# A change to a kernel

A Trainium2 kernel in raw Bass. Each change is traced through the code before it is run; then its result is given, and at the end why.

## The inputs

From the reference program:

~~~python
kernel_name = 'mk_gnn_resnorm_d2_gnn_r8_0d7f06'
~~~

The reference program's inputs, by name, type and shape:

~~~text
x: float32 [12500, 128]
src: int32 [212500]
dst: int32 [212500]
edge_attr_128: float32 [212500, 128]
L0_gnn_WQ: float32 [128, 128]
L0_gnn_WK: float32 [128, 128]
L0_gnn_WV: float32 [128, 128]
L0_gnn_WE: float32 [128, 128]
L0_gnn_bn_gamma: float32 [128]
L0_gnn_bn_beta: float32 [128]
L1_gnn_W: float32 [128, 128]
L1_gnn_att_src: float32 [128]
L1_gnn_att_dst: float32 [128]
L1_gnn_bias_gat: float32 [128]
L1_gnn_W1: float32 [128, 128]
L1_gnn_b1: float32 [128]
L1_gnn_g1: float32 [128]
L1_gnn_be1: float32 [128]
L1_gnn_W2: float32 [128, 128]
L1_gnn_b2: float32 [128]
L1_gnn_g2: float32 [128]
L1_gnn_be2: float32 [128]
~~~

## The kernel

This version passes the check below. Parts that the changes do not touch are left out, as marked.

~~~python
from contextlib import ExitStack
import concourse.bass as bass
from concourse import mybir
F32 = mybir.dt.float32
I32 = mybir.dt.int32
ALU = mybir.AluOpType
ACT = mybir.ActivationFunctionType
AX = mybir.AxisListType.X
P = 128
D = 128
H = 8
DH = D // H
N = 12500
E = 212500
G = 512
NG = -(-N // G)
NP = NG * G
T = G // P
CE = 512
K = CE // P
U = 4
NC = -(-(-(-E // CE)) // U) * U
CR = 104
CJ = NC // CR
W = 64
SG = N // NG
ROW1 = 132
LAST = E - (NC - 1) * CE
# ... lines 29 to 34 stand in the diff
CLIP = 5.0
assert NG * SG == N and CR * CJ == NC and LAST % K == 0 and NG % 2 == 1
WQ, WK, WV, WE, W1G, WM1, WM2 = range(7)
(GAMMA0, BETA0, ASRC, ADST, BGAT, B1, G1, BE1, B2, G2, BE2) = range(11)
class Steps:
    def __init__(self, eng, sem, start=0):
        self.eng, self.sem, self.start, self.n = eng, sem, start, 0
    def ordered(self, ins):
        self.n += 1
        ins.then_inc(self.sem, 1)
# ... lines 45 to 50 stand in the diff
        body(turn * 2 + 1, 1)
    body(NG - 1, 0)
def over_chunks(eng, body, last):
    with eng.Fori(0, last // U - 1) as turn:
        for u in range(U):
            body(turn * U + u, u, False)
    for u in range(U):
        body(last - U + u, u, True)
def at(i, n):
    return bass.ds(i * n, n)
# ... lines 61 to 63 left out
def before(i, slot, each, slots):
    return (i - slot) * (each // slots)
def landed(i, slot, each, slots):
    return before(i, slot, each, slots) + each
# ... lines 68 to 95 left out
def prologue(nc, m, dst_rows, dst_cols, weights, vectors):
    with ExitStack() as ctx:
        sem = lambda name: ctx.enter_context(nc.semaphore(name))
# ... lines 99 to 157 left out
def project(nc, m, x):
    with ExitStack() as ctx:
        sem = lambda name: ctx.enter_context(nc.semaphore(name))
# ... lines 161 to 163 left out
        stored = [sem(f"qkv_stored{s}") for s in range(2)]
        turned, copied, kept = sem("x_turned"), sem("xt_copied"), sem("xt_kept")
        projected, q_out, kv_out = sem("projected"), sem("q_out"), sem("kv_out")
        xn = sb("xn", [P, 2, T, D])
        xt = sb("xt", [P, 2, G])
        q = sb("q", [P, 2, T, D])
        kv = sb("kv", [P, 2, T, 2 * D])
        ps_xt = ps("ps_xt", [P, 2, G])
        ps_qkv = ps("ps_qkv", [P, T, G])
        xg = x.rearrange("(g k p) d -> g p k d", k=T, p=P)
        qg = m["q_table"].rearrange("(g k p) d -> g p k d", k=T, p=P)
        kvg = m["kv_table"].rearrange("(g k p) d -> g p k d", k=T, p=P)
        wqkv = m["w"][:, WQ:WV + 1, :].rearrange("p a d -> p (a d)")
# ... lines 177 to 231 stand in the diff
    with ExitStack() as ctx:
        sem = lambda name: ctx.enter_context(nc.semaphore(name))
        sb = lambda name, shape, dt=F32: ctx.enter_context(nc.sbuf_tensor(name, shape, dt))
        ps = lambda name, shape: ctx.enter_context(nc.psum_tensor(name, shape, F32))
        passed = sem("passed0")
        src_in = [sem(f"src_in{u}") for u in range(U)]
        edge_in = [sem(f"edge_in{u}") for u in range(U)]
        kv_in = [sem(f"kv_in{u}") for u in range(U)]
        hot_ready, turned, copied = sem("hot_ready"), sem("edges_turned"), sem("edges_copied")
        spread, gated, scored = sem("spread"), sem("gated"), sem("scored")
        weighed, valued, summed, added = sem("weighed"), sem("valued"), sem("summed"), sem("added")
# ... lines 243 to 252 left out
        pex = sb("pex", [P, 2, K, D])
        ps_eat = ps("ps_eat", [P, CE])
        ps_hott = ps("ps_hott", [P, CE])
        ps_eh = ps("ps_eh", [P, 2, K, D])
        ps_q = ps("ps_q", [P, 2, K, D])
        ps_sum = ps("ps_sum", [P, 2, CE])
        src_c = src.rearrange("(c p k) -> c p k", p=P, k=K)
        ea_c = edges[0:(NC - 1) * CE].rearrange("(c p k) d -> c p (k d)", p=P, k=K)
        ea_last = edges[(NC - 1) * CE:E].rearrange("(p k) d -> p (k d)", k=K)
        block = ctx.enter_context(nc.Block())
        acc = m["acc"]
        @block.sync
        def _(sp):
            def load_src(c, u):
                sp.dma_start(idx[:, u], row(src_c, c)).then_inc(src_in[u], 16)
            def load_edges(c, u, last=False):
                if last:
                    sp.dma_start(ea[0:LAST // K, u].rearrange("p k d -> p (k d)"), ea_last).then_inc(edge_in[u], 16)
                else:
                    sp.dma_start(ea[:, u].rearrange("p k d -> p (k d)"),
                                 row(ea_c, c)).then_inc(edge_in[u], 16)
            def load_window(c, u):
                base = sp.value_load(m["base_row"][0:1, bass.ds(c, 1)], min_val=0, max_val=N - 1)
                sp.dma_start(qw[:, u], m["q_table"][bass.ds(base, W), :]).then_inc(edge_in[u], 16)
            for u in range(U):
                load_src(u, u)
            for u in range(U):
                load_edges(u, u)
                load_window(u, u)
# ... lines 282 to 288 stand in the diff
            over_chunks(sp, body, NC - U)
        @block.gpsimd
        def _(pool):
            def gather(c, u):
                pool.wait_ge(src_in[u], landed(c, u, 16, U))
                alone(pool, passed)
                for k in range(K):
                    nc.gpsimd.indirect_dma_start(
                        out=kv[:, u, k], out_offset=None, in_=m["kv_table"],
                        in_offset=bass.IndirectOffsetOnAxis(ap=idx[:, u, k:k + 1], axis=0)).then_inc(kv_in[u], 16)
# ... lines 299 to 313 stand in the diff
                    mm = nc.tensor.transpose(ps_hott[0:W, at(k, P)], hot[:, u, k], m["ident"][:])
# ... lines 315 to 323 stand in the diff
                    mm = nc.tensor.matmul(ps_eh[:, b, k], eat[:, b, at(k, P)], m["w"][:, WE], start=True, stop=True)
                mm.then_inc(spread, 1)
            def sum_up(c, u):
                b = u % 2
                pe.wait_ge(valued, c + 1)
                for k in range(K):
                    nc.tensor.matmul(ps_sum[:, b, 0:W], kv[:, u, k, D:2 * D], hot[:, u, k], start=(k == 0), stop=(k == K - 1))
                for k in range(K):
                    mm = nc.tensor.matmul(ps_sum[:, b, W:2 * W], pex[:, b, k], hot[:, u, k],
                                          start=(k == 0), stop=(k == K - 1))
                mm.then_inc(summed, 1)
            turn(0, 0)
            turn(1, 1)
            spread_out(0, 0, True)
            def body(c, u, peeled):
                if not (peeled and c + 2 >= NC):
                    turn(c + 2, (u + 2) % U)
                if not (peeled and c + 1 >= NC):
                    spread_out(c + 1, (u + 1) % U)
                sum_up(c, u)
# ... lines 344 to 361 stand in the diff
            copy_out(1, 1, True)
            weigh(0, 0, True)
            def body(c, u, peeled):
                if not (peeled and c + 2 >= NC):
                    copy_out(c + 2, (u + 2) % U)
                if not (peeled and c + 1 >= NC):
                    weigh(c + 1, (u + 1) % U)
# ... lines 369 to 374 stand in the diff
                                        .unsqueeze(2).to_broadcast([P, K, W]),
                                        m["iota"][:].unsqueeze(1).to_broadcast([P, K, W]),
                                        ALU.is_equal).then_inc(hot_ready, 1)
# ... lines 378 to 390 stand in the diff
                nc.vector.tensor_scalar(score[:, b], score[:, b], CLIP, -CLIP, ALU.min, ALU.max).then_inc(scored, 1)
            def value(c, u):
                b = u % 2
                dve.wait_ge(weighed, c + 1)
                values = kv[:, u, :, D:2 * D]
                nc.vector.tensor_tensor(values, values, pex[:, b], ALU.mult).then_inc(valued, 1)
            def add_up(c, u):
# ... lines 398 to 405 stand in the diff
            nc.vector.memset(acc[:, 1], 0.0).then_inc(clear, 1)
            dve.wait_ge(clear, 2)
            one_hot(0, 0)
            one_hot(1, 1)
            attend(0, 0)
            value(0, 0)
            def body(c, u, peeled):
                if not (peeled and c + 2 >= NC):
                    one_hot(c + 2, (u + 2) % U)
                if not (peeled and c + 1 >= NC):
# ... lines 416 to 436 left out
def nodes0(nc, m):
    with ExitStack() as ctx:
        sem = lambda name: ctx.enter_context(nc.semaphore(name))
# ... lines 440 to 445 left out
        hn_ready, y_ready, y_turned = sem("hn_ready"), sem("y_ready"), sem("y_turned")
        ln_step, ln_ready, x1_ready = sem("ln_step"), sem("ln_ready"), sem("x1_ready")
        x1_turned, x1t_ready, multiplied = sem("x1_turned"), sem("x1t_ready"), sem("multiplied")
        row_ready, logit_read = sem("row_ready"), sem("logit_read")
        taken, kept = sem("taken"), sem("max_kept")
        x1t_out = [sem(f"x1t_out{s}") for s in range(2)]
        row_out = [sem(f"row_out{s}") for s in range(2)]
        acc, vec, w = m["acc"], m["vec"], m["w"]
        stats = sb("bn_slices", [P, NG, 6])
# ... lines 455 to 466 left out
        xl = sb("xl", [P, 2, T, ROW1])
        ad = sb("ad", [1, 2, G])
        logit = sb("logit", [P, G])
        ps_y = ps("ps_y", [P, T, D])
        ps_x1t = ps("ps_x1t", [P, G])
        ps_xl = ps("ps_xl", [P, T, 2 * D])
        ps_xlt = ps("ps_xlt", [P, G])
        ps_logit = ps("ps_logit", [P, G])
        ps_ad = ps("ps_ad", [P, G])
        table = m["xl_table"].rearrange("(g k p) d -> g p k d", k=T, p=P)
# ... lines 477 to 492 stand in the diff
            nc.gpsimd.memset(acc[:, 1], 1.0).then_inc(ones_set, 1)
# ... lines 494 to 505 stand in the diff
            def turn_x1(g):
                pe.wait_ge(x1_ready, g + 1)
                for k in range(T):
                    mm = nc.tensor.transpose(ps_x1t[:, at(k, P)], x1[:, k], m["ident"][:])
# ... lines 510 to 517 stand in the diff
                for k in range(T):
                    mm = nc.tensor.matmul(ps_xl[:, k, 0:ROW1], x1t[:, s, at(k, P)], waug[:], start=True, stop=True)
                mm.then_inc(multiplied, 1)
            turn_y(0, 0)
            def body(g, s, last=False):
                turn_x1(g)
                if not last:
                    turn_y(g + 1, 1 - s)
                multiply(g, s)
            with pe.Fori(0, NG // 2) as turn:
                body(turn * 2, 0)
                body(turn * 2 + 1, 1)
# ... lines 530 to 535 stand in the diff
            nc.scalar.activation(dev[:], mv[:, 1:2], ACT.Sqrt, bias=m["eps"][:]).then_inc(bn_dev, 1)
            act.wait_ge(scale_ready, 1)
            def deviation(g):
# ... lines 539 to 560 stand in the diff
            batch_norm(1, 1)
            deviation(0)
            layer_norm(0, 0)
            def body(g, s, last=False, last_but_one=False):
                keep_x1t(g, s)
                if not (last or last_but_one):
                    batch_norm(g + 2, s)
                if not last:
                    deviation(g + 1)
                rows_out(g, s)
                if not last:
                    layer_norm(g + 1, 1 - s)
            with act.Fori(0, (NG - 3) // 2) as turn:
                body(turn * 2, 0)
                body(turn * 2 + 1, 1)
            body(NG - 3, 0)
            body(NG - 2, 1, last_but_one=True)
# ... lines 578 to 583 stand in the diff
                weight = y[:, 0]
                do(nc.vector.tensor_scalar(weight, acc[:, 1, at(g, G)], ATTN_EPS, None, ALU.add))
                do(nc.vector.reciprocal(weight, weight))
                do(nc.vector.tensor_tensor(part, part, weight, ALU.mult))
                do(nc.vector.tensor_tensor(part, part, acc[:, 2, at(g, G)], ALU.add))
                do(nc.vector.bn_stats(stats[:, bass.ds(g, 1)].rearrange("p a s -> p (a s)"), acc[:, 0, at(g, SG)]))
            do = Steps(dve, h_step, NG * 5).ordered
            nc.vector.bn_aggr(mv[:], stats[:].rearrange("p g s -> p (g s)")).then_inc(bn_var, 1)
            dve.wait_ge(bn_dev, 1)
            batch_norm_scale(nc, do, mv[:], dev[:], scale[:], shift[:],
# ... lines 594 to 601 left out
            def add_x(g, s):
                dve.wait_ge(hn_ready, g + 1)
                nc.vector.tensor_tensor(y[:, s], hn[:, s], acc[:, 2, at(g, G)], ALU.add).then_inc(y_ready, 1)
            def moments(g):
                dve.wait_ge(y_turned, g + 1)
                layer_norm_moments(nc, Steps(dve, ln_step, g * 2).ordered, lambda: alone(dve, passed), ps_y, lst, lmv).then_inc(ln_var, 1)
            def statistics(g, s):
                dve.wait_ge(ln_dev, g + 1)
                layer_norm_scale(nc, Steps(dve, ln_step, g * 2 + 1).ordered, lmv, ldev[:], lsc[:, s],
                                 lsh[:, s]).then_inc(ln_ready, 1)
# ... lines 612 to 621 stand in the diff
            moments(0)
            statistics(0, 0)
            def body(g, s, last=False, last_but_one=False):
                if not (last or last_but_one):
                    add_x(g + 2, s)
                if not last:
                    moments(g + 1)
                take(g)
                if not last:
                    statistics(g + 1, 1 - s)
            with dve.Fori(0, (NG - 3) // 2) as turn:
                body(turn * 2, 0)
                body(turn * 2 + 1, 1)
# ... lines 635 to 641 stand in the diff
        sb = lambda name, shape, dt=F32: ctx.enter_context(nc.sbuf_tensor(name, shape, dt))
        ps = lambda name, shape: ctx.enter_context(nc.psum_tensor(name, shape, F32))
        passed, passed_pe = sem("passed1"), sem("passed1_pe")
        src_in = [sem(f"src1_in{u}") for u in range(U)]
        ad_in = [sem(f"ad_in{u}") for u in range(U)]
        xl_in = [sem(f"xl_in{u}") for u in range(U)]
        logit_step, largest, turned, column = sem("logit_step"), sem("largest"), sem("max_turned"), sem("max_column")
        spread, max_step, shifted = sem("max_spread"), sem("max_step"), sem("shifted")
        weighed, summed, rescaled, added, set_up = sem("weighed1"), sem("summed1"), sem("rescaled"), sem("added1"), sem("set_up")
        idx = sb("idx1", [P, U, K], I32)
# ... lines 652 to 657 left out
        col = sb("col", [W, 2])
        newm = sb("newm", [P, 2, W])
        drop = sb("drop", [P, 2, W])
        fade = sb("fade", [P, 2, W])
        pw = sb("pw", [P, 2, K, W])
        ps_top = ps("ps_top", [P, 2, G])
        ps_max = ps("ps_max", [P, 2, G])
        ps_sum = ps("ps_sum1", [P, 2, CE])
        src_c = src.rearrange("(c p k) -> c p k", p=P, k=K)
        block = ctx.enter_context(nc.Block())
        acc = m["acc"]
        @block.sync
        def _(sp):
            def load_src(c, u):
                sp.dma_start(idx[:, u], row(src_c, c)).then_inc(src_in[u], 16)
            def load_window(c, u):
                base = sp.value_load(m["base_row"][0:1, bass.ds(c, 1)], min_val=0, max_val=N - 1)
                sp.dma_start(adw[:, u], m["ad_row"][bass.ds(base, W)].partition_broadcast(P)).then_inc(ad_in[u], 16)
            for u in range(U):
                load_src(u, u)
            for u in range(U):
                load_window(u, u)
            def body(c, u, peeled):
                sp.wait_ge(largest, c + 1)
                load_window(c + U, u)
                sp.wait_ge(xl_in[u], landed(c, u, 16 * K, U))
                load_src(c + U, u)
            over_chunks(sp, body, NC - U)
        @block.gpsimd
        def _(pool):
            def gather(c, u):
                pool.wait_ge(src_in[u], landed(c, u, 16, U))
                alone(pool, passed)
                for k in range(K):
                    nc.gpsimd.indirect_dma_start(
                        out=xg[:, u, k], out_offset=None, in_=m["xl_table"],
                        in_offset=bass.IndirectOffsetOnAxis(ap=idx[:, u, k:k + 1], axis=0)).then_inc(xl_in[u], 16)
# ... lines 695 to 705 stand in the diff
                nc.tensor.transpose(ps_top[0:W, u % 2, 0:P], top[:, u % 2], m["ident"][:]).then_inc(turned, 1)
            def spread_max(c, u):
                pe.wait_ge(column, c + 1)
                nc.tensor.matmul(ps_max[:, u % 2, 0:W], col[:, u % 2:u % 2 + 1].to_broadcast([W, P]),
# ... lines 710 to 716 stand in the diff
                    mm = nc.tensor.matmul(ps_sum[:, b, W:2 * W], ones[:], pw[:, b, k], start=(k == 0), stop=(k == K - 1))
                mm.then_inc(summed, 1)
            turn_top(0, 0)
            spread_max(0, 0)
            turn_top(1, 1)
            def body(c, u, peeled):
                if not (peeled and c + 1 >= NC):
                    spread_max(c + 1, (u + 1) % U)
                sum_up(c, u)
                if not (peeled and c + 2 >= NC):
                    turn_top(c + 2, (u + 2) % U)
# ... lines 728 to 738 stand in the diff
            def body(c, u, peeled):
                if not (peeled and c + 1 >= NC):
                    weigh(c + 1, (u + 1) % U)
            over_chunks(act, body, NC)
        @block.vector
        def _(dve):
            nc.vector.memset(ones[:], 1.0).then_inc(set_up, 1)
            dve.wait_ge(set_up, 1)
            def logits(c, u, first=False):
                b = u % 2
                do = Steps(dve, logit_step, c * 4).ordered
                t = lg[:, b]
# ... lines 751 to 757 stand in the diff
                do(nc.vector.tensor_tensor(off[:], m["dst_local"][:, bass.ds(c, 1), :].rearrange("p a k -> p (a k)")
                                           .unsqueeze(2).to_broadcast([P, K, W]),
                                           m["iota"][:].unsqueeze(1).to_broadcast([P, K, W]), ALU.not_equal))
                do(nc.vector.scalar_tensor_tensor(t, off[:], MASKED, t, ALU.mult, ALU.add))
                nc.vector.tensor_reduce(top[:, b], t.rearrange("p k w -> p w k"), AX, ALU.max).then_inc(largest, 1)
            def max_column(c, u):
                b = u % 2
                dve.wait_ge(turned, c + 1)
                nc.vector.tensor_reduce(col[:, b:b + 1], ps_top[0:W, b, 0:P], AX, ALU.max).then_inc(column, 1)
            def shift(c, u):
                b = u % 2
                base = dve.value_load(m["base_row"][0:1, bass.ds(c, 1)], min_val=0, max_val=N - 1)
                running = acc[:, 2, bass.ds(base, W)]
                do = Steps(dve, max_step, c * 3).ordered
                dve.wait_ge(spread, c + 1)
                do(nc.vector.tensor_tensor(newm[:, b], running, ps_max[:, b, 0:W], ALU.max))
                do(nc.vector.tensor_tensor(drop[:, b], running, newm[:, b], ALU.subtract))
                do(nc.vector.tensor_tensor(running, running, newm[:, b], ALU.max))
                nc.vector.tensor_tensor(lg[:, b], lg[:, b], newm[:, b].unsqueeze(1).to_broadcast([P, K, W]),
                                        ALU.subtract).then_inc(shifted, 1)
            def add_up(c, u):
# ... lines 779 to 789 stand in the diff
            logits(0, 0, True)
            max_column(0, 0)
            shift(0, 0)
            logits(1, 1, True)
            def body(c, u, peeled):
                if not (peeled and c + 1 >= NC):
                    max_column(c + 1, (u + 1) % U)
                if not (peeled and c + 2 >= NC):
                    logits(c + 2, (u + 2) % U)
                if not (peeled and c + 1 >= NC):
# ... lines 800 to 802 left out
def nodes1(nc, m, out):
    with ExitStack() as ctx:
        sem = lambda name: ctx.enter_context(nc.semaphore(name))
# ... lines 806 to 810 left out
        lin = [sem("lin0"), sem("lin1")]
        lin_out = [sem("lin_out0"), sem("lin_out1")]
# ... lines 813 to 818 left out
        out_stored = [sem(f"out_stored{s}") for s in range(2)]
        h_ready, y_ready, y_turned = sem("h_ready1"), sem("y_ready1"), sem("y_turned1")
        ln_step, ln_ready, normed = sem("ln_step1"), sem("ln_ready1"), sem("normed1")
# ... lines 822 to 824 left out
        y = sb("y_b", [P, 2, G])
        xo = sb("xo", [P, 2, T, D])
        stats = sb("bn_slices1", [P, NG, 6])
        mv = sb("mv1", [P, 2, 2])
        scale, shift, dev = sb("scale1", [P, 2]), sb("shift1", [P, 2]), sb("dev1", [P, 2])
        lst, lmv = sb("lst1", [P, T, 6]), sb("lmv1", [P, T, 2])
        lsc, lsh, ldev = sb("lsc1", [P, 2, T]), sb("lsh1", [P, 2, T]), sb("ldev1", [P, T])
        ps_lin = ps("ps_lin", [P, 2, 512])
        ps_y = ps("ps_y1", [P, 2, T, D])
        out_g = out.rearrange("(g k p) d -> g p k d", k=T, p=P)
# ... lines 835 to 849 stand in the diff
                body(turn * 2 + 1, 1)
# ... lines 851 to 879 stand in the diff
                act.wait_ge(bn_var, layer + 1)
                nc.scalar.activation(dev[:, layer:layer + 1], mv[:, layer, 1:2], ACT.Sqrt,
                                     bias=m["eps"][:]).then_inc(bn_dev, 1)
            over_groups(act, lambda g, s: bias_out(0, g, s))
# ... lines 884 to 890 stand in the diff
            over_groups(act, hidden)
# ... lines 892 to 905 stand in the diff
                last.then_inc(normed, 1)
            last_relu(0, 0)
            def body(g, s):
                last_relu(g + 1, 1 - s)
                normalise(g, s)
            with act.Fori(0, NG // 2) as turn:
                body(turn * 2, 0)
                body(turn * 2 + 1, 1)
# ... lines 914 to 919 stand in the diff
                do(nc.vector.tensor_scalar(part, acc[:, 1, at(g, SG)], SM_EPS, None, ALU.add))
                do(nc.vector.reciprocal(part, part))
# ... lines 922 to 928 stand in the diff
                dve.wait_ge(stat[layer], NG)
                nc.vector.bn_aggr(mv[:, layer], stats[:].rearrange("p g s -> p (g s)")).then_inc(bn_var, 1)
                dve.wait_ge(bn_dev, layer + 1)
                batch_norm_scale(nc, Steps(dve, bn_step, 3 * layer).ordered,
                                 mv[:, layer], dev[:, layer:layer + 1], scale[:, layer:layer + 1], shift[:, layer:layer + 1],
                                 vec[:, G1 + 3 * layer:G1 + 3 * layer + 1],
# ... lines 935 to 941 stand in the diff
                first(turn * 2, 0)
                first(turn * 2 + 1, 1)
            slice_stats(0, NG - 1)
            scales(0)
            over_groups(dve, lambda g, s: slice_stats(1, g))
            scales(1)
# ... lines 948 to 956 stand in the diff
                layer_norm_scale(nc, do, lmv, ldev[:], lsc[:, s], lsh[:, s]).then_inc(ln_ready, 1)
            over_groups(dve, body)
_WEIGHTS = ["L0_gnn_WQ", "L0_gnn_WK", "L0_gnn_WV", "L0_gnn_WE", "L1_gnn_W", "L1_gnn_W1", "L1_gnn_W2"]
_VECTORS = ["L0_gnn_bn_gamma", "L0_gnn_bn_beta", "L1_gnn_att_src", "L1_gnn_att_dst", "L1_gnn_bias_gat", "L1_gnn_b1",
            "L1_gnn_g1", "L1_gnn_be1", "L1_gnn_b2", "L1_gnn_g2", "L1_gnn_be2"]
def kernel(**inputs):
    import numpy as np
    import concourse.bacc as bacc
    from concourse.bass_utils import run_bass_kernel_spmd
# ... lines 966 to 983 left out
~~~

## The check

Each version is built for the chip and then run in the instruction-level simulator with its race detector on. The run must end, and the outputs must be finite and agree with the reference within bounds. A version can fail by a data race, a semaphore race, a deadlock, NaN or inf, wrong values, a read of memory that it has not written, or a refusal by the build. The simulator fills memory that was never written with NaN and refuses most reads of bytes that still belong to an earlier tile. The race detector takes semaphore waits and drains, with what follows from them, as order. Queue order serves between TensorE's matmuls and transposes, except in the row-tile case below; on another engine it does not order a compute instruction's write after an earlier compute instruction's read, whatever the distance. It also counts as data races, when nothing orders them, two engines on one PSUM bank and 32-partition quadrant, reads included; two matmuls from different row tiles of one tiling mode into one bank and quadrant; and two Pool instructions in which different Q7 cores both read or both write the same 16 partitions, the cores being counted from each operand's start partition. A wait on an engine's compute instruction covers its earlier compute instructions. Most reads of SBUF or PSUM bytes last written under another tensor's name are refused, padding included.

## Change 1, to the kernel above

~~~diff
--- before.py
+++ after.py
@@ -29,6 +29,8 @@
 FAR = 1.0e6
 MASKED = -1.0e30
 NORM_EPS = 1e-5
+LEAD = 1
+DMA_LEAD = 16
 ATTN_EPS = 1e-6
 SM_EPS = 1e-16
 SLOPE = 0.2
@@ -45,6 +47,9 @@
         self.eng.wait_ge(self.sem, self.start + self.n)
 def alone(eng, passed):
     eng.sem_inc(passed, 1)
+def lead(eng, sems, by):
+    for sem in sems:
+        eng.sem_inc(sem, by)
 def over_groups(eng, body):
     with eng.Fori(0, NG // 2) as turn:
         body(turn * 2, 0)
@@ -177,55 +182,59 @@
         block = ctx.enter_context(nc.Block())
         @block.sync
         def _(sp):
+            lead(sp, [*stored], DMA_LEAD)
             for s in range(2):
                 sp.dma_start(xn[:, s], xg[s]).then_inc(x_in[s], 16)
             def body(g, s, ahead):
                 if ahead:
                     sp.wait_ge(turned, g + 1)
                     sp.dma_start(xn[:, s], row(xg, g + 2)).then_inc(x_in[s], 16)
-                sp.wait_ge(q_out, g + 1)
+                sp.wait_ge(q_out, g + 1 + LEAD)
                 sp.dma_start(row(qg, g), q[:, s]).then_inc(stored[s], 16)
-                sp.wait_ge(kv_out, g + 1)
+                sp.wait_ge(kv_out, g + 1 + LEAD)
                 sp.dma_start(row(kvg, g), kv[:, s]).then_inc(stored[s], 16)
             with sp.Fori(0, (NG - 3) // 2) as turn:
                 body(turn * 2, 0, True)
                 body(turn * 2 + 1, 1, True)
             for g in range(NG - 3, NG):
                 body(g, g % 2, g + 2 < NG)
-            sp.wait_ge(stored[0], 32 * (NG // 2 + 1))
-            sp.wait_ge(stored[1], 32 * (NG // 2))
+            sp.wait_ge(stored[0], 32 * (NG // 2 + 1) + DMA_LEAD)
+            sp.wait_ge(stored[1], 32 * (NG // 2) + DMA_LEAD)
         @block.tensor
         def _(pe):
+            lead(pe, [projected], LEAD)
             def body(g, s):
                 pe.wait_ge(x_in[s], landed(g, s, 16, 2))
-                pe.wait_ge(kept, g)
+                pe.wait_ge(kept, g + LEAD)
                 for k in range(T):
                     mm = nc.tensor.transpose(ps_xt[:, s, at(k, P)], xn[:, s, k], m["ident"][:])
                 mm.then_inc(turned, 1)
                 pe.wait_ge(copied, g + 1)
-                pe.wait_ge(kv_out, g)
-                pe.wait_ge(q_out, g)
+                pe.wait_ge(kv_out, g + LEAD)
+                pe.wait_ge(q_out, g + LEAD)
                 for k in range(T):
                     mm = nc.tensor.matmul(ps_qkv[:, k, 0:3 * D], xt[:, s, at(k, P)], wqkv, start=True, stop=True)
                 mm.then_inc(projected, 1)
             over_groups(pe, body)
         @block.scalar
         def _(act):
+            lead(act, [q_out], LEAD)
             def body(g, s):
                 act.wait_ge(turned, g + 1)
-                act.wait_ge(projected, g)
+                act.wait_ge(projected, g + LEAD)
                 nc.scalar.copy(xt[:, s], ps_xt[:, s]).then_inc(copied, 1)
-                act.wait_ge(projected, g + 1)
-                act.wait_ge(stored[s], before(g, s, 32, 2))
+                act.wait_ge(projected, g + 1 + LEAD)
+                act.wait_ge(stored[s], before(g, s, 32, 2) + DMA_LEAD)
                 nc.scalar.mul(q[:, s], ps_qkv[:, :, 0:D], DH ** -0.5).then_inc(q_out, 1)
             over_groups(act, body)
         @block.vector
         def _(dve):
+            lead(dve, [kept, kv_out], LEAD)
             def body(g, s):
                 dve.wait_ge(copied, g + 1)
                 nc.vector.tensor_copy(m["acc"][:, 2, at(g, G)], ps_xt[:, s]).then_inc(kept, 1)
-                dve.wait_ge(q_out, g + 1)
-                dve.wait_ge(stored[s], before(g, s, 32, 2))
+                dve.wait_ge(q_out, g + 1 + LEAD)
+                dve.wait_ge(stored[s], before(g, s, 32, 2) + DMA_LEAD)
                 nc.vector.tensor_copy(kv[:, s], ps_qkv[:, :, D:3 * D]).then_inc(kv_out, 1)
             over_groups(dve, body)
 def edges0(nc, m, src, edges):
@@ -282,7 +291,7 @@
             def body(c, u, peeled):
                 sp.wait_ge(turned, c + 1)
                 load_edges(c + U, u, peeled and c + U == NC - 1)
-                sp.wait_ge(spread, c + 1)
+                sp.wait_ge(spread, c + 1 + LEAD)
                 load_window(c + U, u)
                 sp.wait_ge(kv_in[u], landed(c, u, 16 * K, U))
                 load_src(c + U, u)
@@ -299,15 +308,16 @@
             for u in range(U):
                 gather(u, u)
             def body(c, u, peeled):
-                pool.wait_ge(summed, c + 1)
+                pool.wait_ge(summed, c + 1 + LEAD)
                 gather(c + U, u)
             over_chunks(pool, body, NC - U)
         @block.tensor
         def _(pe):
+            lead(pe, [spread, summed], LEAD)
             def turn(c, u):
                 pe.wait_ge(edge_in[u], landed(c, u, 32, U))
                 pe.wait_ge(hot_ready, c + 1)
-                pe.wait_ge(copied, c)
+                pe.wait_ge(copied, c + LEAD)
                 for k in range(K):
                     nc.tensor.transpose(ps_eat[:, at(k, P)], ea[:, u, k], m["ident"][:])
                 for k in range(K):
@@ -315,9 +325,9 @@
                 mm.then_inc(turned, 1)
             def spread_out(c, u, first=False):
                 b = u % 2
-                pe.wait_ge(copied, c + 1)
+                pe.wait_ge(copied, c + 1 + LEAD)
                 if not first:
-                    pe.wait_ge(gated, c - 1)
+                    pe.wait_ge(gated, c - 1 + LEAD)
                 for k in range(K):
                     nc.tensor.matmul(ps_q[:, b, k], hott[:, b, at(k, P)], qw[:, u], start=True, stop=True)
                 for k in range(K):
@@ -344,18 +354,19 @@
             over_chunks(pe, body, NC)
         @block.scalar
         def _(act):
+            lead(act, [copied], LEAD)
             def copy_out(c, u, first=False):
                 b = u % 2
                 act.wait_ge(turned, c + 1)
                 if not first:
-                    act.wait_ge(spread, c - 1)
+                    act.wait_ge(spread, c - 1 + LEAD)
                 nc.scalar.copy(eat[:, b], ps_eat[:])
                 nc.scalar.copy(hott[:, b], ps_hott[0:W, :]).then_inc(copied, 1)
             def weigh(c, u, first=False):
                 b = u % 2
                 act.wait_ge(scored, c + 1)
                 if not first:
-                    act.wait_ge(summed, c - 1)
+                    act.wait_ge(summed, c - 1 + LEAD)
                 nc.scalar.activation(pex[:, b].rearrange("p k (h d) -> p (k h) d", d=DH),
                                      score[:, b].unsqueeze(2).to_broadcast([P, K * H, DH]), ACT.Exp).then_inc(weighed, 1)
             copy_out(0, 0, True)
@@ -369,6 +380,7 @@
             over_chunks(act, body, NC)
         @block.vector
         def _(dve):
+            lead(dve, [gated, added], LEAD)
             def one_hot(c, u):
                 nc.vector.tensor_tensor(hot[:, u],
                                         m["dst_local"][:, bass.ds(c, 1), :].rearrange("p a k -> p (a k)")
@@ -378,13 +390,13 @@
             def attend(c, u):
                 b = u % 2
                 flat = lambda v: v.rearrange("p k d -> p (k d)")
-                dve.wait_ge(spread, c + 1)
+                dve.wait_ge(spread, c + 1 + LEAD)
                 dve.wait_ge(kv_in[u], landed(c, u, 16 * K, U))
                 nc.vector.tensor_tensor(prod[:].rearrange("p (k d) -> p k d", d=D), ps_q[:, b],
                                         kv[:, u, :, 0:D], ALU.mult).then_inc(mult, 1)
                 dve.wait_ge(mult, c * 2 + 1)
                 nc.vector.tensor_tensor(prod[:], prod[:], flat(ps_eh[:, b]), ALU.mult).then_inc(gated, 1)
-                dve.wait_ge(gated, c + 1)
+                dve.wait_ge(gated, c + 1 + LEAD)
                 nc.vector.tensor_reduce(score[:, b], prod[:].rearrange("p (h d) -> p h d", d=DH), AX,
                                         ALU.add).then_inc(mult, 1)
                 dve.wait_ge(mult, c * 2 + 2)
@@ -398,8 +410,8 @@
                 b = u % 2
                 base = dve.value_load(m["base_row"][0:1, bass.ds(c, 1)], min_val=0, max_val=N - 1)
                 window = acc[:, 0:2, bass.ds(base, W)]
-                dve.wait_ge(summed, c + 1)
-                dve.wait_ge(added, c)
+                dve.wait_ge(summed, c + 1 + LEAD)
+                dve.wait_ge(added, c + LEAD)
                 nc.vector.tensor_tensor(window, window, ps_sum[:, b, 0:2 * W].rearrange("p (a w) -> p a w", w=W),
                                         ALU.add).then_inc(added, 1)
             nc.vector.memset(acc[:, 0], 0.0).then_inc(clear, 1)
@@ -477,16 +489,17 @@
         block = ctx.enter_context(nc.Block())
         @block.sync
         def _(sp):
+            lead(sp, [*x1t_out, *row_out], DMA_LEAD)
             def body(g, s):
                 sp.wait_ge(x1t_ready, g + 1)
                 sp.dma_start(m["x1t_table"][:, at(g, G)], x1t[:, s]).then_inc(x1t_out[s], 16)
-                sp.wait_ge(row_ready, g + 1)
+                sp.wait_ge(row_ready, g + 1 + LEAD)
                 sp.dma_start(row(table, g), xl[:, s]).then_inc(row_out[s], 16)
                 sp.dma_start(m["ad_row"][at(g, G)].unsqueeze(0), ad[:, s]).then_inc(row_out[s], 16)
             over_groups(sp, body)
             for s in range(2):
-                sp.wait_ge(x1t_out[s], 16 * ((NG + 1 - s) // 2))
-                sp.wait_ge(row_out[s], 32 * ((NG + 1 - s) // 2))
+                sp.wait_ge(x1t_out[s], 16 * ((NG + 1 - s) // 2) + DMA_LEAD)
+                sp.wait_ge(row_out[s], 32 * ((NG + 1 - s) // 2) + DMA_LEAD)
         @block.gpsimd
         def _(pool):
             pool.wait_ge(scale_ready, 1)
@@ -494,12 +507,13 @@
             pool.wait_ge(ones_set, 1)
         @block.tensor
         def _(pe):
+            lead(pe, [x1_turned], LEAD)
             nc.tensor.transpose(ps_x1t[:, 0:D], w[:, W1G], m["ident"][:]).then_inc(wt_turned, 1)
             pe.wait_ge(wt_copied, 1)
             nc.tensor.matmul(ps_ad[:, 0:2], w1gt[:], vec[:, ASRC:ADST + 1], start=True, stop=True).then_inc(wa_made, 1)
             pe.wait_ge(wa_ready, 1)
             def turn_y(g, s):
-                pe.wait_ge(y_ready, g + 1)
+                pe.wait_ge(y_ready, g + 1 + LEAD)
                 for k in range(T):
                     mm = nc.tensor.transpose(ps_y[:, k], y[:, s, at(k, P)], m["ident"][:])
                 mm.then_inc(y_turned, 1)
@@ -510,8 +524,8 @@
                 mm.then_inc(x1_turned, 1)
             def multiply(g, s):
                 pe.wait_ge(x1t_ready, g + 1)
-                pe.wait_ge(row_ready, g)
-                pe.wait_ge(taken, 2 * g)
+                pe.wait_ge(row_ready, g + LEAD)
+                pe.wait_ge(taken, 2 * g + LEAD)
                 nc.tensor.matmul(ps_xlt[:], w[:, W1G], x1t[:, s], start=True, stop=True)
                 nc.tensor.matmul(ps_logit[:], wa_both[:], x1t[:, s], start=True, stop=True)
                 nc.tensor.matmul(ps_ad[0:1, :], wa[:, 1:2], x1t[:, s], start=True, stop=True)
@@ -530,6 +544,7 @@
             body(NG - 1, 0, True)
         @block.scalar
         def _(act):
+            lead(act, [row_ready], LEAD)
             act.wait_ge(wt_turned, 1)
             nc.scalar.copy(w1gt[:], ps_x1t[:, 0:D]).then_inc(wt_copied, 1)
             act.wait_ge(bn_var, 1)
@@ -539,22 +554,22 @@
                 act.wait_ge(ln_var, g + 1)
                 nc.scalar.activation(ldev[:], lmv[:, :, 1], ACT.Sqrt, bias=m["eps"][:]).then_inc(ln_dev, 1)
             def batch_norm(g, s):
-                act.wait_ge(y_ready, g - 1)
+                act.wait_ge(y_ready, g - 1 + LEAD)
                 nc.scalar.activation(hn[:, s], acc[:, 0, at(g, G)], ACT.Identity, bias=shift[:], scale=scale[:]).then_inc(hn_ready, 1)
             def layer_norm(g, s):
                 act.wait_ge(ln_ready, g + 1)
-                act.wait_ge(x1_turned, g)
+                act.wait_ge(x1_turned, g + LEAD)
                 for k in range(T):
                     last = nc.scalar.activation(x1[:, k], ps_y[:, k], ACT.Identity, bias=lsh[:, s, k:k + 1],
                                                 scale=lsc[:, s, k:k + 1])
                 last.then_inc(x1_ready, 1)
             def keep_x1t(g, s):
-                act.wait_ge(x1_turned, g + 1)
-                act.wait_ge(x1t_out[s], before(g, s, 16, 2))
+                act.wait_ge(x1_turned, g + 1 + LEAD)
+                act.wait_ge(x1t_out[s], before(g, s, 16, 2) + DMA_LEAD)
                 nc.scalar.copy(x1t[:, s], ps_x1t[:]).then_inc(x1t_ready, 1)
             def rows_out(g, s):
                 act.wait_ge(multiplied, g + 1)
-                act.wait_ge(row_out[s], before(g, s, 32, 2))
+                act.wait_ge(row_out[s], before(g, s, 32, 2) + DMA_LEAD)
                 nc.scalar.copy(xl[:, s], ps_xl[:, :, 0:ROW1])
                 nc.scalar.copy(ad[:, s], ps_ad[0:1, :]).then_inc(row_ready, 1)
             nc.scalar.activation(hn[:, 0], acc[:, 0, 0:G], ACT.Identity, bias=shift[:], scale=scale[:]).then_inc(hn_ready, 1)
@@ -578,6 +593,7 @@
             body(NG - 1, 0, last=True)
         @block.vector
         def _(dve):
+            lead(dve, [taken, y_ready, kept], LEAD)
             with dve.Fori(0, NG, 1) as g:
                 do = Steps(dve, h_step, g * 5).ordered
                 part = acc[:, 0, at(g, G)]
@@ -612,10 +628,10 @@
             def take(g):
                 dve.wait_ge(multiplied, g + 1)
                 dve.wait_ge(hn_ready, g + 1)
-                dve.wait_ge(kept, g)
+                dve.wait_ge(kept, g + LEAD)
                 nc.vector.tensor_copy(acc[:, 0, at(g, G)], ps_xlt[:]).then_inc(taken, 1)
                 nc.vector.tensor_copy(logit[:], ps_logit[:]).then_inc(taken, 1)
-                dve.wait_ge(taken, 2 * g + 2)
+                dve.wait_ge(taken, 2 * g + 2 + LEAD)
                 nc.vector.scalar_tensor_tensor(acc[:, 2, at(g, G)], logit[:], SLOPE, logit[:], ALU.mult, ALU.max).then_inc(kept, 1)
             add_x(0, 0)
             add_x(1, 1)
@@ -635,7 +651,7 @@
             body(NG - 3, 0)
             body(NG - 2, 1, last_but_one=True)
             body(NG - 1, 0, last=True)
-            dve.wait_ge(kept, NG)
+            dve.wait_ge(kept, NG + LEAD)
 def edges1(nc, m, src):
     with ExitStack() as ctx:
         sem = lambda name: ctx.enter_context(nc.semaphore(name))
@@ -695,11 +711,12 @@
             for u in range(U):
                 gather(u, u)
             def body(c, u, peeled):
-                pool.wait_ge(summed, c + 1)
+                pool.wait_ge(summed, c + 1 + LEAD)
                 gather(c + U, u)
             over_chunks(pool, body, NC - U)
         @block.tensor
         def _(pe):
+            lead(pe, [summed], LEAD)
             def turn_top(c, u):
                 pe.wait_ge(largest, c + 1)
                 alone(pe, passed_pe)
@@ -710,7 +727,7 @@
                                  m["ident"][0:W, 0:W], start=True, stop=True).then_inc(spread, 1)
             def sum_up(c, u):
                 b = u % 2
-                pe.wait_ge(weighed, c + 1)
+                pe.wait_ge(weighed, c + 1 + LEAD)
                 for k in range(K):
                     nc.tensor.matmul(ps_sum[:, b, 0:W], xg[:, u, k, 0:D], pw[:, b, k], start=(k == 0), stop=(k == K - 1))
                 for k in range(K):
@@ -728,11 +745,12 @@
             over_chunks(pe, body, NC)
         @block.scalar
         def _(act):
+            lead(act, [weighed], LEAD)
             def weigh(c, u, first=False):
                 b = u % 2
                 act.wait_ge(shifted, c + 1)
                 if not first:
-                    act.wait_ge(summed, c - 1)
+                    act.wait_ge(summed, c - 1 + LEAD)
                 nc.scalar.activation(fade[:, b], drop[:, b], ACT.Exp)
                 nc.scalar.activation(pw[:, b], lg[:, b], ACT.Exp).then_inc(weighed, 1)
             weigh(0, 0, True)
@@ -751,7 +769,7 @@
                 dve.wait_ge(ad_in[u], landed(c, u, 16, U))
                 dve.wait_ge(xl_in[u], landed(c, u, 16 * K, U))
                 if not first:
-                    dve.wait_ge(weighed, c - 1)
+                    dve.wait_ge(weighed, c - 1 + LEAD)
                 do(nc.vector.tensor_tensor(t, xg[:, u, :, D:D + 1].to_broadcast([P, K, W]),
                                            adw[:, u].unsqueeze(1).to_broadcast([P, K, W]), ALU.add))
                 do(nc.vector.scalar_tensor_tensor(t, t, SLOPE, t, ALU.mult, ALU.max))
@@ -779,11 +797,11 @@
                 b = u % 2
                 base = dve.value_load(m["base_row"][0:1, bass.ds(c, 1)], min_val=0, max_val=N - 1)
                 window = acc[:, 0:2, bass.ds(base, W)]
-                dve.wait_ge(weighed, c + 1)
+                dve.wait_ge(weighed, c + 1 + LEAD)
                 nc.vector.tensor_tensor(window, window, fade[:, b].unsqueeze(1).to_broadcast([P, 2, W]),
                                         ALU.mult).then_inc(rescaled, 1)
                 dve.wait_ge(rescaled, c + 1)
-                dve.wait_ge(summed, c + 1)
+                dve.wait_ge(summed, c + 1 + LEAD)
                 nc.vector.tensor_tensor(window, window, ps_sum[:, b, 0:2 * W].rearrange("p (a w) -> p a w", w=W),
                                         ALU.add).then_inc(added, 1)
                 dve.wait_ge(added, c + 1)
@@ -835,15 +853,16 @@
         block = ctx.enter_context(nc.Block())
         @block.sync
         def _(sp):
+            lead(sp, [*out_stored], DMA_LEAD)
             def load(g, s):
                 sp.dma_start(x1t[:, s], m["x1t_table"][:, at(g, G)]).then_inc(x1_in[s], 16)
             load(0, 0)
             load(1, 1)
             def body(g, s, ahead=True):
                 if ahead:
-                    sp.wait_ge(y_ready, g + 1)
+                    sp.wait_ge(y_ready, g + 1 + LEAD)
                     load(g + 2, s)
-                sp.wait_ge(normed, g + 1)
+                sp.wait_ge(normed, g + 1 + LEAD)
                 sp.dma_start(row(out_g, g), xo[:, s]).then_inc(out_stored[s], 16)
             with sp.Fori(0, (NG - 3) // 2) as turn:
                 body(turn * 2, 0)
@@ -851,29 +870,31 @@
             for g in range(NG - 3, NG):
                 body(g, g % 2, g + 2 < NG)
             for s in range(2):
-                sp.wait_ge(out_stored[s], 16 * ((NG + 1 - s) // 2))
+                sp.wait_ge(out_stored[s], 16 * ((NG + 1 - s) // 2) + DMA_LEAD)
         @block.tensor
         def _(pe):
+            lead(pe, [*lin, y_turned], LEAD)
             def linear(layer):
                 def body(g, s):
                     pe.wait_ge(o_ready if layer == 0 else relu_ready, g + 1)
-                    pe.wait_ge(lin_out[layer], g)
+                    pe.wait_ge(lin_out[layer], g + LEAD)
                     nc.tensor.matmul(ps_lin[:, s, 0:SG], w[:, WM1 + layer], (o if layer == 0 else r)[:, s, 0:SG],
                                      start=True, stop=True).then_inc(lin[layer], 1)
                 over_groups(pe, body)
             linear(0)
             linear(1)
             def body(g, s):
-                pe.wait_ge(y_ready, g + 1)
-                pe.wait_ge(normed, g)
+                pe.wait_ge(y_ready, g + 1 + LEAD)
+                pe.wait_ge(normed, g + LEAD)
                 for k in range(T):
                     mm = nc.tensor.transpose(ps_y[:, s, k], y[:, s, at(k, P)], m["ident"][:])
                 mm.then_inc(y_turned, 1)
             over_groups(pe, body)
         @block.scalar
         def _(act):
+            lead(act, [*lin_out, normed], LEAD)
             def bias_out(layer, g, s):
-                act.wait_ge(lin[layer], g + 1)
+                act.wait_ge(lin[layer], g + 1 + LEAD)
                 nc.scalar.activation(acc[:, layer, at(g, SG)], ps_lin[:, s, 0:SG], ACT.Identity,
                                      bias=vec[:, B1 + 3 * layer:B1 + 3 * layer + 1]).then_inc(lin_out[layer], 1)
             def bn_deviation(layer):
@@ -884,7 +905,7 @@
             bn_deviation(0)
             act.wait_ge(scaled[0], 1)
             def hidden(g, s):
-                act.wait_ge(lin[1], g)
+                act.wait_ge(lin[1], g + LEAD)
                 nc.scalar.activation(r[:, s, 0:SG], acc[:, 0, at(g, SG)], ACT.Relu, bias=shift[:, 0:1],
                                      scale=scale[:, 0:1]).then_inc(relu_ready, 1)
                 bias_out(1, g, s)
@@ -892,14 +913,14 @@
             bn_deviation(1)
             act.wait_ge(scaled[1], 1)
             def last_relu(g, s):
-                act.wait_ge(y_ready, g)
+                act.wait_ge(y_ready, g + LEAD)
                 nc.scalar.activation(r[:, s], acc[:, 1, at(g, G)], ACT.Relu, bias=shift[:, 1:2],
                                      scale=scale[:, 1:2]).then_inc(h_ready, 1)
             def normalise(g, s):
                 act.wait_ge(ln_var, g + 1)
                 nc.scalar.activation(ldev[:], lmv[:, :, 1], ACT.Sqrt, bias=m["eps"][:]).then_inc(ln_dev, 1)
                 act.wait_ge(ln_ready, g + 1)
-                act.wait_ge(out_stored[s], before(g, s, 16, 2))
+                act.wait_ge(out_stored[s], before(g, s, 16, 2) + DMA_LEAD)
                 for k in range(T):
                     last = nc.scalar.activation(xo[:, s, k], ps_y[:, s, k], ACT.Identity, bias=lsh[:, s, k:k + 1],
                                                 scale=lsc[:, s, k:k + 1])
@@ -914,6 +935,7 @@
             normalise(NG - 1, 0)
         @block.vector
         def _(dve):
+            lead(dve, [y_ready], LEAD)
             def divide(g, s):
                 do = Steps(dve, div_step, g * 3).ordered
                 part = o[:, s]
@@ -922,7 +944,7 @@
                 do(nc.vector.tensor_tensor(part, acc[:, 0, at(g, SG)], part, ALU.mult))
                 nc.vector.tensor_scalar(part, part, vec[:, BGAT:BGAT + 1], None, ALU.add).then_inc(o_ready, 1)
             def slice_stats(layer, g):
-                dve.wait_ge(lin_out[layer], g + 1)
+                dve.wait_ge(lin_out[layer], g + 1 + LEAD)
                 nc.vector.bn_stats(stats[:, bass.ds(g, 1)].rearrange("p a s -> p (a s)"),
                                    acc[:, layer, at(g, SG)]).then_inc(stat[layer], 1)
             def scales(layer):
@@ -935,7 +957,7 @@
                                  vec[:, BE1 + 3 * layer:BE1 + 3 * layer + 1]).then_inc(scaled[layer], 1)
             divide(0, 0)
             def first(g, s):
-                dve.wait_ge(lin[0], g)
+                dve.wait_ge(lin[0], g + LEAD)
                 divide(g + 1, 1 - s)
                 slice_stats(0, g)
             with dve.Fori(0, NG // 2) as turn:
@@ -948,9 +970,9 @@
             def body(g, s):
                 dve.wait_ge(h_ready, g + 1)
                 dve.wait_ge(x1_in[s], landed(g, s, 16, 2))
-                dve.wait_ge(y_turned, g)
+                dve.wait_ge(y_turned, g + LEAD)
                 nc.vector.scalar_tensor_tensor(y[:, s], x1t[:, s], 2.0, r[:, s], ALU.mult, ALU.add).then_inc(y_ready, 1)
-                dve.wait_ge(y_turned, g + 1)
+                dve.wait_ge(y_turned, g + 1 + LEAD)
                 do = Steps(dve, ln_step, g * 2).ordered
                 layer_norm_moments(nc, do, lambda: alone(dve, passed), ps_y[:, s], lst, lmv).then_inc(ln_var, 1)
                 dve.wait_ge(ln_dev, g + 1)
~~~

### Trace

1. The diff in order.
- Constants `LEAD = 1` and `DMA_LEAD = 16`, and a helper `lead` that issues `eng.sem_inc(sem, by)`.
- `project`: leads on `stored`, `projected`, `q_out`, `kept`, `kv_out`, with their waits raised.
- `edges0`: leads on `spread`, `summed` (PE), `copied` (ACT), `gated`, `added` (DVE), with waits raised.
- `nodes0`: `x1t_out`, `row_out` (SP, 16), `x1_turned` (PE), `row_ready` (ACT), `taken`, `y_ready`, `kept` (DVE).
- `edges1`: `summed` (PE), `weighed` (ACT).
- `nodes1`: `out_stored` (SP, 16), `lin[0..1]`, `y_turned` (PE), `lin_out[0..1]`, `normed` (ACT), `y_ready` (DVE).
- No buffer, bank, shape or operand changes.

2. What is to hold here: each led semaphore gets its offset once, from the engine whose work increments it and before that work, and every wait on it rises by the same amount. A wait left unraised passes one turn early, which can give a race. A wait raised without a lead can hang. All leads stand outside every `Fori`, so each runs once.

3. `project`, engine semaphores. PE's `mm.then_inc(projected, 1)`: waits are ACT `g + LEAD` and `g + 1 + LEAD`. At g=0 these are 1 and 2; the lead gives 1, the first matmul set gives 2. `q_out` (ACT): SP `g + 1 + LEAD`, PE `g + LEAD`, DVE `g + 1 + LEAD`, all raised. `kv_out` (DVE): SP and PE, both raised. `kept` (DVE): PE `g + LEAD`, raised. `turned` and `copied` have no lead here and keep `g + 1`. At g=24, the last since NG = 25, PE needs `kept` 25: lead 1 plus 24 copies. Exact.

4. `project`, `stored`. Does a DMA increment stand in for the lead? Slot 0 at g=0: ACT and DVE wait for 0+16. SP issues the lead before any store, and the first store waits for `q_out` 2, which follows ACT's own wait. DVE's wait for 16 is met by the lead whenever it is tested, because no DMA on the semaphore can precede the lead. At g=2: (2-0)*16 + 16 = 48, that is lead 16 and both 16s of g=0. The g=2 stores cannot have begun before ACT writes q; DVE's wait at 48 may overlap the q store of g=2, but ACT had to see 48 first and DVE waits on that `q_out`. Partial counts therefore cannot fill it. End: slot 0 has 13 groups, 32*13+16 = 432; slot 1 has 12, 400. Both match `NG // 2 + 1` and `NG // 2`.

5. The Trainium skill's DMA page says to dedicate a semaphore to DMA, have it 0 at first DMA use, and wait for multiples of 16. Does a lead of 16 break this? The value at first use is 16, not 0, which departs from that advice. The waits remain multiples of 16, and each threshold still requires every earlier 16 in full, as counted above. Nothing printed shows a builder check on it. It remains a residual doubt, not a failure.

6. `edges0`. `copied`: PE `turn` `c + LEAD`, `spread_out` `c + 1 + LEAD`. At start `turn(0)` needs 1 (the lead), `turn(1)` needs 2 (copy 0), `spread_out(0)` needs 2. ACT's copy 0 needs `turned` 1 only, so there is no cycle. `spread`: SP `c + 1 + LEAD`, ACT `c - 1 + LEAD`, DVE `c + 1 + LEAD`. For c=2, copy_out needs 2, meaning spread 0 is done, which frees `hott[:, 0]`. `summed`: Pool, `weigh`, `add_up`, all raised. `gated`: PE at c=1 needs 1, the lead; DVE's own wait at c=0 needs 2, lead plus its multiply. `added`: `c + LEAD`. The last trip c=415 has `summed` 417 = 416 + 1. `mult`, `weighed`, `valued` and `hot_ready` have neither lead nor raise.

7. `nodes0`. `y_ready`: `turn_y` at g+2, `batch_norm` at g; g=1 needs 1, the lead, while g=2 needs 2, add_x(0) done, so `hn[:, 0]` is free. `x1_turned`: `layer_norm` g+1, `keep_x1t` g+2; the W1G transpose increments `wt_turned`, not this one. `taken`: two per group; PE needs 2g+1, DVE 2g+3 after its two copies. `kept`: g+1 inside `take`, NG+1 = 26 at the end, from lead and 25 updates. `row_ready`: SP g+2, PE g+1. `x1t_out[0]` ends at 16*13+16 and `row_out[0]` at 32*13+16; slot 1 has 12 groups. `rows_out` at g=2 asks 48, which requires both 16s of group 0, since group 2's stores wait on that same copy.

8. `edges1`. `summed` waits: Pool, `weigh`, `add_up`. `weighed` waits: `sum_up`, `logits`, `add_up`. All carry LEAD. `added` is not led in this phase and its wait stays `c + 1`; it is a different semaphore from the led one in `edges0`. `logits(2)` needs `weighed` 2, so `lg[:, 0]` was read by weigh(0). Closed.

9. `nodes1`. `lin[0]`: `first` g+1 and `bias_out` g+2; `lin[1]`: `hidden` g+1 and `bias_out` g+2. `lin_out`: PE g+1, `slice_stats` g+2. `y_turned`: DVE g+1 and g+2. `y_ready`: SP load g+2, PE g+2, `last_relu` g+1. `normed`: SP g+2, PE g+1. `out_stored[0]` final 16*13+16 = 224: lead and 13 stores. `last_relu(1, 1)` needs `y_ready` 2, so y(0) has read its r; the same spacing as before.

10. Can the `sem_inc`, a sequencer instruction, fire at a harmful time? The Trainium skill's PSUM page warns that an increment on a sequencer instruction signals no completion of earlier engine work. Here the lead claims no completion: for most led semaphores it replaces a wait at 0 that was open from the start. It precedes all of that engine's completion increments in the block, so no later count can be attained without it. A lead arriving late only delays a waiter. No lead waits on anything, so no cycle arises.

11. Do the raised values or amounts overflow? The DMA counts peak at 6656 for `kv_in`, untouched; led counts stay below 450. `sem_inc` with 1 is already used by `alone`; 16 is only a different amount. Any clears between phases would be in unseen code; each block already opens with immediate increments from other engines, such as the DVE memset on `clear`. The omitted lines 416 to 436 and 800 to 802 cannot be checked for waits on led semaphores.

12. Weighing: every printed wait on every led semaphore moves by exactly its lead, and the incrementing engine matches each time. The riskiest new access is DVE's write of `kv[:, s]` behind `stored` at 48, closed by `dve.wait_ge(q_out, g + 1 + LEAD)` together with ACT's own `stored` wait. The remaining doubt is an engine increment on a DMA semaphore. The forecast is a pass.

Verdict before the run: it passes the check (chance of passing: 88 in 100).

### Result

The version passed the check.

## Why change 1 passed

A near version failed with a semaphore race:

~~~text
SemaphoreRace: DVE (I-1904) increments semaphore 157:y_ready from 1 to 2 and is not ordered after Activation (I-1704)'s wait for it >= 1, which can be met by SP (I-1542) (incremented it to 1) and also by this update: on hardware the wait may pass after either.
~~~

From that version to this one (the hunks that bear on the fault; 18 others are left out):

~~~diff
--- before.py
+++ after.py
@@ -487,5 +490,5 @@
         @block.sync
         def _(sp):
-            lead(sp, [row_ready, taken, y_ready, x1_turned, kept], [*x1t_out, *row_out])
+            lead(sp, [*x1t_out, *row_out], DMA_LEAD)
             def body(g, s):
                 sp.wait_ge(x1t_ready, g + 1)
@@ -589,4 +594,5 @@
         @block.vector
         def _(dve):
+            lead(dve, [taken, y_ready, kept], LEAD)
             with dve.Fori(0, NG, 1) as g:
                 do = Steps(dve, h_step, g * 5).ordered
~~~

The rule comes from the message: a wait must not be one that increments from two unordered sources can meet, where the one that the wait did not count is not ordered after the wait either. In this version the weakest place is ACT's `act.wait_ge(y_ready, g - 1 + LEAD)` in `batch_norm(1, 1)`, which asks for 1.

In the near version SP issued the lead on `y_ready`, through `lead(sp, [row_ready, taken, y_ready, x1_turned, kept], ...)`, while DVE raised the same semaphore by `.then_inc(y_ready, 1)` in `add_x`. Nothing ordered SP's increment (I-1542) against DVE's (I-1904, likely an `add_x`), or DVE's after Activation's wait, so the value 1 could come from either. The message says exactly this of Activation's wait I-1704.

Now `lead(dve, [taken, y_ready, kept], LEAD)` opens DVE's own program. The lead precedes every `add_x`, so `y_ready` reaches 1 by the lead, and `add_x(0, 0)` then takes it to 2. SP keeps `lead(sp, [*x1t_out, *row_out], DMA_LEAD)`; it also issues the stores that raise those semaphores, after the lead.

Every printed wait on `y_ready` in `nodes0` carries `LEAD`, so the counts still separate the turns: `batch_norm(2, 0)` needs 2, the lead plus `add_x(0, 0)`. In the near version the totals were the same, so by counting a late SP lead would only delay waiters. Its effect on a chip is not run.

The trace in hindsight. The forecast was right. Steps 2 and 10 decided it: the offset comes "from the engine whose work increments it and before that work", so "no later count can be attained without it". They do not name the two-source race that the message reports.

One side remark is false. Step 11 says "each block already opens with immediate increments from other engines, such as the DVE memset on `clear`". That increment is a `.then_inc` on a memset, and in `project` the printed PE, ACT and DVE bodies begin with waits.

The recounted values hold, among them 417, 432, 48, 26 and 224. Step 5's doubt about a DMA semaphore at 16 on first use is settled for build and simulator only; the Trainium skill's DMA page asks for 0, and a chip is not run. Step 11 names omitted lines it could not check.

To carry over. When a change gives semaphores a starting offset, check besides the raised waits that the offset is issued ahead of the regular increments by the engine that makes or issues them, or that those increments are otherwise ordered after the offset or after the waits it meets; with neither order, an offset from another engine lets a wait be met by either source.
